# A change to a kernel

A Trainium2 kernel in raw Bass. Each change is traced through the code before it is run; then its result is given, and at the end why.

## The inputs

From the reference program:

~~~python
kernel_name = 'mk_xattn_ffn_d2_seqx_r8_ec6e37'
~~~

The reference program's inputs, by name, type and shape:

~~~text
x: float32 [4, 512, 128]
ctx_1024: float32 [4, 154, 128]
mask_BxS2_if0: int32 [4, 154]
L0_xattn_Wk: float32 [128, 128]
L0_xattn_bk: float32 [128]
L0_xattn_Wv: float32 [128, 128]
L0_xattn_bv: float32 [128]
L0_xattn_Wq: float32 [128, 128]
L0_xattn_bq: float32 [128]
L0_xattn_Woff: float32 [80, 128]
L0_xattn_boff: float32 [80]
L0_xattn_Wo: float32 [128, 128]
L0_xattn_bo: float32 [128]
L0_ffn_gate_w: float32 [32, 128]
L0_ffn_w1: float32 [32, 128, 96]
L0_ffn_w3: float32 [32, 128, 96]
L0_ffn_w2: float32 [32, 96, 128]
L0_ffn_e_bias: float32 [32]
L1_xattn_Wq: float32 [16, 128, 8]
L1_xattn_bq: float32 [16, 8]
L1_xattn_Wk: float32 [16, 128, 8]
L1_xattn_bk: float32 [16, 8]
L1_xattn_Wv: float32 [16, 128, 8]
L1_xattn_bv: float32 [16, 8]
L1_xattn_gamma: float32 [128]
L1_xattn_beta: float32 [128]
L1_ffn_gate_W: float32 [8, 128]
L1_ffn_W_gate: float32 [8, 512, 128]
L1_ffn_W_up: float32 [8, 512, 128]
L1_ffn_W_down: float32 [8, 128, 512]
~~~

## The kernel

This version passes the check below. Parts that the changes do not touch are left out, as marked.

~~~python
import math
from collections import namedtuple
from contextlib import ExitStack
import concourse.bass as bass
from concourse import mybir
F32 = mybir.dt.float32
F32R = mybir.dt.float32r
BF16 = mybir.dt.bfloat16
I32 = mybir.dt.int32
U32 = mybir.dt.uint32
ALU = mybir.AluOpType
ACT = mybir.ActivationFunctionType
AX_X = mybir.AxisListType.X
P = 128
B, S, D = 4, 512, 128
M = 154
H, HD = 16, 8
NK = 5
QT = S // P
GH = 4
NG = H // GH
HK = H * NK
CW = 162
E0, I0, K0 = 32, 96, 4
# ... lines 25 to 30 left out
TOKENS = B * S
# ... lines 32 to 41 left out
HALVES = (slice(0, 2), slice(2, 4))
# ... lines 43 to 56 left out
POST_USES = ("ctxT", "y", "xnT", "lg", "rank")
T0 = K0 * TOKENS // P + E0
REGION = TOKENS + P
# ... lines 60 to 69 stand in the diff
CHUNKS = F1D // P
TILES = K1 * TOKENS // P + E1 - 1
PAD_ROW = K1 * TOKENS
SCALED_RESULTS = ((2, (0, 1)), (3, (0, 1)))
GATHERED = [16 * K0 * B] * QT + [0] * 2
SCATTERED = [16 * K0 * NT // 2] * 2 + [0]
# ... lines 76 to 109 left out
EXPERT_LOADS = 8
# ... lines 111 to 113 left out
TABLE_IN_RANGE = "the tile table is made on the chip: row sums of tile counts bounded by the shapes, and an expert held to the last one"
Norm = namedtuple("Norm", "st mv var log rstd shift")
_OUTS = [((B, S, D), "float32")]
class Steps:
    def __init__(self, eng, sem):
        self.eng, self.sem, self.n = eng, sem, 0
    def tick(self, ins):
        self.n += 1
        return ins.then_inc(self.sem, 1)
# ... lines 123 to 125 left out
    def link(self, ins):
        self.tick(ins)
        self.settle()
def seq_kernel(nc, a, out):
    ctx = ExitStack()
    with ctx:
# ... lines 132 to 136 left out
        index = nc.dram_tensor("index", [2, HK, S], BF16).ap()
        xs = nc.dram_tensor("xs", [XS_ROWS, D], F32).ap()
# ... lines 139 to 142 left out
        pcol = sb("pcol", [P, 8 + GH])
# ... lines 144 to 170 left out
        irow = sb("irow", [P, P])
# ... lines 172 to 175 left out
        ebase = sb("ebase", [P, E0])
        cx = sb("cx", [D, B, CW])
        XR = sb("XR", [P, NT, D])
# ... lines 179 to 185 left out
        efill = sb("efill", [P, E0])
        efilli = sb("efilli", [1, E0], I32)
        nil = sb("nil", [P, D])
# ... lines 189 to 225 left out
        rsc = ssb("rsc", [P, QT, E0])
# ... lines 227 to 230 left out
        roh = ssb("roh", [P, QT, K0, E0])
        rtmp = ssb("rtmp", [P, QT, K0, E0])
        rmask = ssb("rmask", [P, QT + 1, E0], BF16)
        rsum = ssb("rsum", [P, 2, QT])
# ... lines 235 to 238 left out
        Kbd = ksb("Kbd", [P, B, NG, GH, 160], F32R)
        Kb2 = ksb("Kb2", [P, B, NG, P], F32R)
# ... lines 241 to 245 left out
        psb = lambda name, shape, dt=F32: sb(name, shape, dt, p_ctx)
        tn = psb("tn", [P, 4, E0])
# ... lines 248 to 253 stand in the diff
            khi = sb("khi", [P, 2 * B, NG // 2, M], F32R, key_ctx)
        x0 = psb("x0", [P, XB0, D])
        x0h = psb("x0h", [D, 2, 2 * P], F32R)
        x0l = psb("x0l", [D, 2, 2 * P], F32R)
        s0 = psb("s0", [P, 2, 2, I0])
# ... lines 259 to 265 stand in the diff
            w0r = sb("w0r", [D, E0 * 2 * I0], F32, raw_ctx)
        w0l = psb("w0l", [D, E0 * 2 * I0], F32R)
        wd0 = psb("wd0", [I0, E0 * D])
# ... lines 269 to 273 left out
        yb = asb("yb", [P, 2, QT, K0, D])
# ... lines 275 to 380 left out
        def _(sp):
            sp.dma_start(XR[:, 0:QT], a["x"][0:1].rearrange("a (t p) d -> p (a t) d", p=P)).then_inc(s["consts_in"], 16)
# ... lines 383 to 388 left out
            for dst_, src in consts:
                sp.dma_start(dst_, src).then_inc(s["consts_in"], 16)
# ... lines 391 to 395 left out
            for dst_, src in late:
                sp.dma_start(dst_, src).then_inc(s["late_in"], 16)
            sp.wait_ge(s["consts_made"], 2)
            spare = xs[E0 * REGION:E0 * REGION + E0 * P].rearrange("(c p) d -> p c d", p=P)
            def load_experts(n):
                cols = slice(n * E0 * 2 * I0 // EXPERT_LOADS, (n + 1) * E0 * 2 * I0 // EXPERT_LOADS)
                down = slice(n * E0 * D // EXPERT_LOADS, (n + 1) * E0 * D // EXPERT_LOADS)
                rows = slice(n * E0 // EXPERT_LOADS, (n + 1) * E0 // EXPERT_LOADS)
                sp.dma_start(w0r[:, cols], a["w0"][:, cols]).then_inc(s["experts0_in"], 16)
                sp.dma_start(wd0[:, down], a["wd0"][:, down]).then_inc(s["experts0_in"], 16)
                sp.dma_start(spare[:, rows], nil[:].unsqueeze(1).to_broadcast([P, E0 // EXPERT_LOADS, D])).then_inc(s["fill_out"], 16)
            def store_index(b):
                sp.wait_ge(s["index_ready"], b + 1)
                sp.dma_start(index[b % 2], ibf[:]).then_inc(s["index_out"], 16)
            def spread(g):
                b, n = divmod(g, STEPS)
                if n == 0:
                    sp.wait_ge(s["index_out"], 16 * (b + 1))
                if g >= SLOTS_OH:
                    sp.wait_ge(s["g_ps"], g - SLOTS_OH + 1)
                rows = index[b % 2, GH * n:GH * n + GH]
                landed = s["oh_in%d" % (g % SLOTS_OH)]
                sp.dma_start(oh[:, g % SLOTS_OH, 0:GH, :], rows.unsqueeze(0).to_broadcast([P, GH, S])).then_inc(landed, 16)
                sp.dma_start(oh[:, g % SLOTS_OH, GH, :], rows.unsqueeze(0).to_broadcast([P // GH, GH, S])).then_inc(landed, 16)
            store_index(0)
            for g in range(ALL_STEPS):
                b, n = divmod(g, STEPS)
                if n == INDEX_STEP and b + 1 < B:
                    store_index(b + 1)
# ... lines 425 to 446 stand in the diff
                sp.wait_ge(s["x0_ps"], m - XPAIRS + 1)
                for i in (2 * m, 2 * m + 1):
                    load_tile(i)
            def store_rows(b):
                sp.wait_ge(s["xn3_ready"], b + 1)
                if b:
                    sp.wait_ge(s["xrows_out"], 16 * b)
                sp.dma_start(xrows[b * S:(b + 1) * S].rearrange("(t p) d -> p t d", p=P), xn3[:, b % 2]).then_inc(s["xrows_out"], 16)
            sp.wait_ge(s["y0_ps"], PAIRS)
            sp.wait_ge(s["x2_ready"], 1)
            sp.dma_start(wg1r[:], a["wg1"]).then_inc(s["expert_in"], 16)
            sp.dma_start(wu1r[:], a["wu1"]).then_inc(s["expert_in"], 16)
            for b in range(B - 1):
                store_rows(b)
            sp.wait_ge(s["ot_ps"], B * NG)
            sp.wait_ge(s["ot_ev"], B * NG)
            sp.dma_start(wd1[:], a["wd1"]).then_inc(s["expert_in"], 16)
            store_rows(B - 1)
            for j in range(YBUFS):
                sp.wait_ge(s["scattered%d" % j], SCATTERED[j] + 16 * len(range(j, TILES, YBUFS)))
            results = zrows[0:PAD_ROW].rearrange("(k c p) d -> p k c d", k=K1, p=P)
            for b in range(B):
                sp.dma_start(zb[:, b, 0], results[:, 0, b * QT:(b + 1) * QT]).then_inc(s["z_in%d" % b], 16)
            for b in range(B):
                sp.wait_ge(s["x_sum"], b + 1)
                sp.dma_start(out[b:b + 1].rearrange("a (t p) d -> p (a t) d", p=P), XR[:, b * QT:(b + 1) * QT])\
                  .then_inc(s["out_in"], 16)
            sp.wait_ge(s["out_in"], 16 * B)
        @block.gpsimd
        def _(pool):
            pool.memset(nil[:], 0.0).then_inc(s["consts_made"], 1)
# ... lines 478 to 482 left out
            def prep(b, n):
# ... lines 484 to 489 left out
                if n == 3:
                    if b == 0:
                        pool.wait_ge(s["late_in"], 16 * N_LATE)
                        pool.tensor_copy(irowb[:], irow[:]).then_inc(s["consts_made"], 1)
                        pool.tensor_copy(upperb[:], upper[:]).then_inc(s["consts_made"], 1)
                        pool.memset(onesb[:], 1.0).then_inc(s["consts_made"], 1)
                        for i in range(2):
                            pool.tensor_scalar(bmask[:, i], bqk1[:, i], pcol[:, 3 + i:4 + i], None, ALU.mult).then_inc(s["consts_made"], 1)
                    pool.wait_ge(s["xn0_ready"], b + 1)
                    rows = XR[:, b * QT:(b + 1) * QT]
                    pool.tensor_tensor(rows, rows, bo[:].unsqueeze(1).to_broadcast([P, QT, D]), ALU.add).then_inc(s["bias_added"], 1)
                for i, (at, _, ch) in enumerate(table_slots(b, 11, 13)):
                    if n == at:
# ... lines 503 to 506 left out
                        pool.tensor_tensor(tabr, tabf, tt[:, 0, ch], ALU.subtract).then_inc(s["tab_split"], 1)
                        pool.wait_ge(s["tab_split"], 2 * b + i + 1)
                        c.link(pool.tensor_copy(tt[:, 1, ch], tabr))
                        pool.tensor_tensor(tt[:, 2, ch], tabr, tt[:, 1, ch], ALU.subtract).then_inc(s["tab_ready"], 1)
# ... lines 511 to 563 left out
            for n in range(QT * K0):
                scatter_rows(B - 1, n)
            for z in (V2d[:], NMp[:]):
                pool.memset(z, 0.0).then_inc(s["zeros_made"], 1)
# ... lines 568 to 573 stand in the diff
            def gather_results(b, n):
                if b:
                    pool.wait_ge(s["x2_ready"], b)
                t = n // 2
                for k in range(n % 2 * 2, n % 2 * 2 + 2):
                    pool.indirect_dma_start(yb[:, b % 2, t, k, :], None, ys[:],
                                            bass.IndirectOffsetOnAxis(ap=yrow0[:, QT * b + t, k:k + 1], axis=0))\
                        .then_inc(s["gathered%d" % t], 16)
            def add_results(b, n):
                y = yb[:, b % 2]
                if n < 2:
                    half = slice(2 * n, 2 * n + 2)
                    for t in (2 * n, 2 * n + 1):
                        pool.wait_ge(s["gathered%d" % t], 16 * K0 * (b + 1))
# ... lines 588 to 590 left out
                else:
                    c.link(pool.tensor_tensor(y[:, :, 0], y[:, :, 0], y[:, :, 1], ALU.add))
                    rows = XR[:, b * QT:(b + 1) * QT]
                    pool.tensor_tensor(rows, rows, y[:, :, 0], ALU.add).then_inc(s["x2_ready"], 1)
            def add_beta(b):
                rows = XR[:, b * QT:(b + 1) * QT]
                pool.wait_ge(s["xn2_ready"], b + 1)
                pool.tensor_tensor(rows, rows, beta[:].unsqueeze(1).to_broadcast([P, QT, D]), ALU.add).then_inc(s["beta_added"], 1)
            def add_attention(b):
                rows = XR[:, b * QT:(b + 1) * QT]
# ... lines 601 to 605 left out
                pool.tensor_tensor(rows, rows, att[:, b % 2], ALU.add).then_inc(s["x3_ready"], 1)
            def split_expert(n):
# ... lines 608 to 615 left out
                pool.tensor_tensor(low[:, cols], raw[:, cols], high[:, cols].bitcast(F32), ALU.subtract).then_inc(s["experts1_split"], 1)
# ... lines 617 to 633 left out
            def gather(i):
                if i >= XBUFS:
                    pool.wait_ge(s["xg_ps"], i - XBUFS + 1)
                pool.indirect_dma_start(xg[:, i % XBUFS, :], None, xrows[:],
                                        bass.IndirectOffsetOnAxis(ap=tok[:, i:i + 1], axis=0)).then_inc(s["gathered%d" % (i % XBUFS)], 16)
# ... lines 639 to 651 left out
        def _(act):
# ... lines 653 to 662 left out
            def prep(b, n):
                rows = XR[:, b * QT:(b + 1) * QT]
                if n == 1:
                    deviation(NA, "0", b + 1)
                if n == 2:
                    norm_apply(NA, rows, xn0, b, "xn0").then_inc(s["xn0_ready"], 1)
# ... lines 669 to 678 left out
            def keys(i):
                act.wait_ge(s["k_ps"], i + 1)
                for j in range(2):
                    g = 2 * (i % 2) + j
                    src, bias = PS[:, KV_BANKS[i % 2], j * 256:j * 256 + M], bqk1[:, 1, g:g + 1]
                    act.activation(ktmp[:, i, j, :], src, ACT.Identity, bias=bias)
                    last = act.activation(khi[:, i, j, :], src, ACT.Identity, bias=bias)
# ... lines 686 to 692 stand in the diff
            def values(b):
                act.wait_ge(s["v_ps"], b + 1)
                act.copy(V1[:, b], PS[:, VALUE_BANKS[b % 2], :]).then_inc(s["v_ev"], 1)
            def post(b, n):
# ... lines 697 to 701 left out
                if n == 14:
                    if b >= 2:
                        act.wait_ge(s["scattered%d" % (b % 2)], 16 * QT * K0 * (b // 2))
# ... lines 705 to 708 left out
                if n == 16:
# ... lines 710 to 714 left out
                    act.activation(rsc[:], rsc[:], ACT.Exp, scale=-1.0).then_inc(s["scored"], 1)
            def last_post():
# ... lines 717 to 721 left out
                for h, ts in enumerate(HALVES):
                    deviation(NB, "1", B + h, ts)
                for h, ts in enumerate(HALVES):
# ... lines 725 to 727 left out
                for h, ts in enumerate(HALVES):
                    act.wait_ge(s["post_ps"], first + 6 + h + 1)
                    lg = PS[:, LG_BANKS[h], ts.start * E0:ts.stop * E0].rearrange("p (t e) -> p t e", e=E0)
# ... lines 731 to 737 stand in the diff
                tail = oh[:, slot, GH, :]
                act.wait_ge(s["oh_in%d" % slot], 32 * (g // SLOTS_OH + 1))
                logs.link(act.activation(tail, tail, ACT.Abs, bias=pcol[:, 1:2], scale=-1.0))
                act.activation(tail, tail, ACT.Relu, bias=pcol[:, 6:7], scale=-1.0).then_inc(s["oh_tail"], 1)
# ... lines 742 to 747 left out
            for g in steps():
# ... lines 749 to 772 left out
                if g >= HIGH_FIRST and (g - HIGH_FIRST) % 3 == 0 and (g - HIGH_FIRST) // 3 < HIGH_PIECES:
                    cols = piece((g - HIGH_FIRST) // 3, HIGH_PIECES)
# ... lines 775 to 788 stand in the diff
                spread_bands(i)
            act.preload_act_table_set("silu_and_others")
# ... lines 791 to 795 left out
            def tail_values(b):
                bank = PS[:, KV_BANKS[b % 2], :]
                act.wait_ge(s["v_ps"], B + b + 1)
                act.wait_ge(s["zeros_made"], 1)
                for j in range(GH):
# ... lines 801 to 806 stand in the diff
                    high_pair(m + 1)
                if m < PAIRS:
# ... lines 809 to 933 left out
        def _(dve):
# ... lines 935 to 954 left out
            def prep(b, n):
                rows = XR[:, b * QT:(b + 1) * QT]
# ... lines 957 to 988 left out
                if n == "floor":
# ... lines 990 to 995 left out
                    dve.tensor_tensor(dxf[:], v0[:], v1[:], ALU.subtract).then_inc(s["index_ready"], 1)
                for i, (at, use, ch) in enumerate(table_slots(b, 11, 13)):
                    if n == at:
# ... lines 999 to 1006 left out
                        dve.tensor_tensor(t4[:, :, :, 1, :], ps[:, 1], t4[:, :, :, 0, :], ALU.subtract).then_inc(s["tab_f"], 1)
# ... lines 1008 to 1024 left out
            def post(b, n):
                rows = XR[:, b * QT:(b + 1) * QT]
                if n == 11:
                    dve.wait_ge(s["post_ps"], post_use(b, "y") + 1)
                    dve.wait_ge(s["bias_added"], b + 1)
                    dve.tensor_tensor(rows, rows, PS[:, 2, :].rearrange("p (t d) -> p t d", t=QT), ALU.add).then_inc(s["post_read"], 1)
# ... lines 1031 to 1047 left out
                if n == 20:
                    with nc.allow_low_precision("sums of zeros and ones, at most one"):
                        dve.reduce_sum(rmask[:, 0:QT, :], roh[:].rearrange("p t k e -> p t e k"), AX_X).then_inc(s["mask_ready"], 1)
# ... lines 1051 to 1057 left out
                if n == 23:
# ... lines 1059 to 1061 left out
                    dve.tensor_tensor(efill[:], efill[:], rank[:, QT, :], ALU.add).then_inc(s["post_read"], 1)
# ... lines 1063 to 1067 left out
            def low_weights(i):
                cols = piece(i, LOW_PIECES)
                dve.wait_ge(s["experts0_high"], HIGH_PIECES)
                dve.tensor_tensor(w0l[:, cols], w0r[:, cols], w0h[:, cols].bitcast(F32), ALU.subtract).then_inc(s["experts0_low"], 1)
            def last_post():
                b, first = B - 1, len(POST_USES) * (B - 1)
                rows = XR[:, b * QT:(b + 1) * QT]
# ... lines 1075 to 1086 left out
                dve.wait_ge(s["scattered%d" % (b % 2)], 16 * QT * K0 * (b // 2))
                for h, ts in enumerate(HALVES):
                    dve.wait_ge(s["rs1"], B + h)
                    for t in range(ts.start, ts.stop):
                        last = dve.tensor_scalar(xn1[:, b % 2, t, :], rows[:, t, :], NB.mv[:, t, 0:1], NB.rstd[:, t:t + 1],
# ... lines 1092 to 1097 stand in the diff
                    c.link(dve.tensor_tensor(rbi[:, ts], rsc[:, ts], eb0[:].unsqueeze(1).to_broadcast([P, 2, E0]), ALU.add))
                    for t in range(ts.start, ts.stop):
# ... lines 1100 to 1105 left out
                    c.link(dve.tensor_tensor(roh[:, ts], irow[:, 0:E0].unsqueeze(1).unsqueeze(1).to_broadcast(shape),
                                             rif[:, ts, 0:K0].unsqueeze(3).to_broadcast(shape), ALU.is_equal))
                def masks(ts):
                    with nc.allow_low_precision("sums of zeros and ones, at most one"):
                        dve.reduce_sum(rmask[:, ts, :], roh[:, ts].rearrange("p t k e -> p t e k"), AX_X).then_inc(s["mask_ready"], 1)
                def rows_of(h, ts):
# ... lines 1112 to 1114 left out
                    c.link(dve.tensor_tensor(rpos[:, ts], rank[:, ts, :], efill[:].unsqueeze(1).to_broadcast([P, 2, E0]), ALU.add))
                    c.link(dve.tensor_tensor(rtmp[:, ts], roh[:, ts], rpos[:, ts].unsqueeze(2).to_broadcast([P, 2, K0, E0]), ALU.mult))
                    c.link(dve.reduce_sum(rowf[:, mine, :], rtmp[:, ts], AX_X))
                    dve.tensor_copy(row0[:, mine, :], rowf[:, mine, :]).then_inc(s["rows_made"], 1)
                    c.tick(dve.tensor_copy(chosen[:, mine, :], rif[:, ts, 0:K0]))
                    return rank
# ... lines 1121 to 1139 stand in the diff
            def peak(q):
                dve.wait_ge(s["sc_raw"], q + 1)
                dve.reduce_max(sm[:, 0, :], sc[:].rearrange("p k q -> p q k"), AX_X).then_inc(s["peak_ready"], 1)
            def share(q):
                dve.wait_ge(s["sc_exp"], q + 1)
                c.link(dve.reduce_sum(sm[:, 1, :], ee[:].rearrange("p k q -> p q k"), AX_X))
                dve.reciprocal(sm[:, 2, :], sm[:, 1, :]).then_inc(s["share_ready"], 1)
            def combine(q):
# ... lines 1148 to 1151 left out
                dve.reduce_sum(ctok[:, :, g * GH * HD:(g + 1) * GH * HD],
                               vv[:, q % 3].rearrange("p (t j) c k s -> p t (j c) (k s)", t=QT), AX_X).then_inc(s["comb_done"], 1)
# ... lines 1154 to 1185 left out
            def one_hot(g):
# ... lines 1187 to 1189 left out
                dve.tensor_scalar(main, main, pcol[:, 0:1], None, ALU.is_equal).then_inc(s["oh_main"], 1)
            for g in range(OH_LEAD):
                one_hot(g)
            for g in steps():
# ... lines 1194 to 1221 left out
                        prep(b, part)
                for b, n in posts:
# ... lines 1224 to 1239 stand in the diff
            c.tick(dve.tensor_scalar(ttab[:, 1:2], ttab[:, 3:4], float(E0 - 1), None, ALU.min))
            c.tick(dve.scalar_tensor_tensor(out=ttab[:, 0:1], in0=pcol[:, 0:1], scalar=float(P), in1=ttab[:, 0:1], op0=ALU.mult, op1=ALU.add))
# ... lines 1242 to 1244 left out
            dve.tensor_copy(tabi[:], PS[0:1, 1, 0:2 * P].rearrange("p (v i) -> p v i", v=2)).then_inc(s["tables_made"], 1)
            ids = chosen[:].rearrange("p t k -> p (t k)")
# ... lines 1247 to 1268 stand in the diff
                if n // 2 == 0:
                    c.link(dve.tensor_tensor(tsel[:, part], ids[:, part].unsqueeze(2).to_broadcast(shape),
                                             irow[:, 0:E0].unsqueeze(1).to_broadcast(shape), ALU.is_equal))
                if n // 2 == 1:
                    c.link(dve.tensor_tensor(tsel[:, part], tsel[:, part], skip.unsqueeze(1).to_broadcast(shape), ALU.mult))
                if n // 2 == 2:
                    c.link(dve.reduce_sum(ids[:, part], tsel[:, part], AX_X))
                if n == 5:
                    dve.tensor_tensor(yrow0[:].rearrange("p t k -> p (t k)"), back, ids, ALU.subtract).then_inc(s["yrows_made"], 1)
            def low_pair(m):
# ... lines 1279 to 1281 left out
                dve.tensor_tensor(x0l[:, m % 2, :], PS[:, 0, 0:2 * P], x0h[:, m % 2, :].bitcast(F32), ALU.subtract).then_inc(s["x0l_ready"], 1)
            low_pair(0)
            for m in range(PAIRS + 2):
                if m + 1 < PAIRS:
                    low_pair(m + 1)
                if m < PAIRS:
                    dve.wait_ge(s["s0_ready"], m + 1)
                    if m >= 2:
# ... lines 1290 to 1295 stand in the diff
                    u = m - 2
                    dve.wait_ge(s["y0_ps"], u + 1)
# ... lines 1298 to 1301 left out
            for t in range(QT):
                if t == 0:
                    dve.wait_ge(s["zeros_made"], 2)
                dve.wait_ge(s["gathered%d" % t], 16 * K0)
# ... lines 1306 to 1313 left out
            def maxima(b, j):
                for n, (kind, g, t) in enumerate(MAX_UNITS):
# ... lines 1316 to 1325 left out
                    dve.reduce_max(nmx[:, t, :], src, AX_X).then_inc(s["mx_used"], 1)
                    if t == QT - 1:
# ... lines 1328 to 1331 left out
                        dve.scalar_tensor_tensor(out=nm[:, :, :, 25], in0=nmx[:], scalar=-1.0, in1=nmh[:].bitcast(F32),
                                                 op0=ALU.mult, op1=ALU.subtract).then_inc(s["nm_ready"], 1)
# ... lines 1334 to 1356 left out
            for r in range(FRONT_FIRST, PERIOD * (B - 1) + BACK_LAST + 1):
# ... lines 1358 to 1367 left out
                for b in reversed(range(B)):
                    q = r - PERIOD * b
                    rows = XR[:, b * QT:(b + 1) * QT]
# ... lines 1371 to 1373 left out
                    if q == -9:
                        if b:
                            dve.wait_ge(s["side_read"], SIDE["xn2T", b - 1, 0] + 1)
                        norm_apply(NA, rows, xn2, "0", B + b + 1).then_inc(s["xn2_ready"], 1)
# ... lines 1378 to 1398 left out
                    if q == 22:
                        if b >= 2:
                            dve.wait_ge(s["xrows_out"], 16 * (b - 1))
                        norm_apply(NC, rows, xn3[:, b % 2], "3", b + 1).then_inc(s["xn3_ready"], 1)
# ... lines 1403 to 1418 left out
            for it in range(SINK):
                if it in SHIFTED:
# ... lines 1421 to 1424 left out
                    dve.tensor_tensor(sR[:], sR[:], over_experts(m), ALU.subtract).then_inc(s["sk_row_in"], 1)
# ... lines 1426 to 1428 left out
                    if it == 0:
                        dve.reduce_max(scol[:, 0, :], sR[:].rearrange("p t e -> p e t"), AX_X).then_inc(s["sk_part_max"], 1)
                        dve.wait_ge(s["columns_turned"], 2)
                        dve.reduce_max(smx[:], PS[0:E1, 0, 0:P], AX_X).then_inc(s["sk_col_max"], 1)
# ... lines 1433 to 1437 left out
                if it == 0:
                    dve.wait_ge(s["sk_col_spread"], 1)
                    dve.tensor_tensor(sQ[:], sR[:], over_tokens(PS[:, 0, P:P + E1]), ALU.subtract).then_inc(s["sk_col_in"], 1)
# ... lines 1441 to 1446 left out
                dve.reduce_sum(scol[:, 5, :], sE[:].rearrange("p t e -> p e t"), AX_X).then_inc(s["sk_part_sum"], 1)
# ... lines 1448 to 1452 left out
                if it in SCALED:
                    dve.wait_ge(s["sk_col_sum"], it + 1)
                    dve.reciprocal(inverse, totals).then_inc(s["sk_col_inv"], 1)
# ... lines 1456 to 1477 left out
            ntile, start = tcnt[:, 0, :], tcnt[:, 1, :]
# ... lines 1479 to 1505 left out
            dve.tensor_tensor(tiles_of[:, :, 2, :], tiles_of[:, :, 0, :],
                              irow[:, 0:K1 * NT].unsqueeze(2).to_broadcast(wide), ALU.mult).then_inc(s["tiles_made"], 1)
# ... lines 1508 to 1523 left out
            def low_rows(i):
# ... lines 1525 to 1527 left out
                dve.tensor_tensor(xgl[:, i % 2, :], PS[:, 0, 0:P], xgh[:, i % 2, :].bitcast(F32), ALU.subtract).then_inc(s["xgl_ready"], 1)
# ... lines 1529 to 1543 left out
            for i in range(B):
                dve.wait_ge(s["z_in%d" % i], 16 * K1)
                scaled = dict(SCALED_RESULTS).get(i, ())
                if scaled:
                    dve.wait_ge(s["z_scaled"], [b for b, _ in SCALED_RESULTS].index(i) + 1)
                rows = XR[:, i * QT:(i + 1) * QT]
                for k in range(K1):
                    if k in scaled:
                        last = dve.tensor_tensor(rows, rows, zb[:, i, k], ALU.add)
                    for t in range(0 if k in scaled else QT):
                        row = i * QT + t
# ... lines 1555 to 1560 left out
        def _(pe):
# ... lines 1562 to 1565 left out
            def prep(b, n):
# ... lines 1567 to 1588 left out
                for at, use, ch in table_slots(b, 10, 12):
                    if n == at:
# ... lines 1591 to 1594 left out
                        for i in range(2):
                            rows = ctail[:, i, :] if ch else cx[:, b, i:i + P]
# ... lines 1597 to 1608 left out
            def keys(i):
                b, n = divmod(i, 2)
                if i == 0:
                    pe.wait_ge(s["vv_used"], ALL_STEPS)
                if i >= 2:
                    pe.wait_ge(s["k_ev"], i - 1)
                for j in range(2):
                    g = 2 * n + j
                    last = pe.matmul(PS[:, KV_BANKS[i % 2], j * 256:j * 256 + M], wk1[:, g * P:(g + 1) * P], cx[:, b, 1:1 + M],
                                     start=True, stop=True)
                last.then_inc(s["k_ps"], 1)
            def values(b):
                if b >= 2:
                    pe.wait_ge(s["v_ev"], b - 1)
                bank = PS[:, VALUE_BANKS[b % 2], :]
                pe.matmul(bank, cx[:, b, 1:1 + P], wv1[:], start=True, stop=False)
                pe.matmul(bank, vrow[:, 1:1 + P], bv1[:], start=False, stop=True).then_inc(s["v_ps"], 1)
# ... lines 1626 to 1659 left out
            def last_post():
# ... lines 1661 to 1671 left out
                for h, ts in enumerate(HALVES):
# ... lines 1673 to 1676 left out
                for h, ts in enumerate(HALVES):
                    pe.wait_ge(s["post_read"], first + 2 + h + 1)
                    for t in range(ts.start, ts.stop):
# ... lines 1680 to 1686 stand in the diff
                    rank = PS[:, RANK_BANKS[h], 0:(QT + 1) * E0].rearrange("p (t e) -> p t e", e=E0)
                    pe.matmul(rank[:, ts.start:end], upperb[:], rmask[:, ts.start:end], start=True, stop=False, skip_group_check=True)
                    for t in range(ts.stop if h else ts.start + 1):
                        at = max(t + 1, ts.start)
# ... lines 1691 to 1701 stand in the diff
                o = PS[:, 5 + g % 2, :]
                if n == 0:
# ... lines 1704 to 1736 left out
                    post(b, n)
            last_post()
            pe.wait_ge(s["table_ready"], 1)
# ... lines 1740 to 1745 stand in the diff
            pe.wait_ge(s["tables_made"], 2)
            pe.wait_ge(s["experts0_high"], HIGH_PIECES)
            pe.wait_ge(s["experts0_low"], LOW_PIECES)
            def turn_pair(m):
# ... lines 1750 to 1752 left out
                for i in (2 * m, 2 * m + 1):
                    last = pe.transpose(PS[:, 0, (i % 2) * P:(i % 2 + 1) * P], x0[:, i % XB0, :], ident[:])
# ... lines 1755 to 1761 left out
            pe.wait_ge(s["k_ev"], 2 * B)
            def experts_of(m):
# ... lines 1764 to 1771 stand in the diff
                if m < PAIRS:
                    pe.wait_ge(s["x0h_ready"], m + 1)
# ... lines 1774 to 1776 left out
                    for i in range(2):
                        xh, xl = x0h[:, m % 2, i * P:(i + 1) * P], x0l[:, m % 2, i * P:(i + 1) * P]
                        o = PS[:, 1 + m % 2, i * 2 * I0:(i + 1) * 2 * I0]
                        w = bass.ds(expert[2 * m + i] * (2 * I0), 2 * I0)
# ... lines 1781 to 1814 left out
            def maxima(b, j):
                for n, (kind, g, t) in enumerate(MAX_UNITS):
                    if n // 2 - 1 != j:
                        continue
# ... lines 1819 to 1825 stand in the diff
                        pe.wait_ge(s["v_ev"], 2 * B)
                    if kind == "turn":
# ... lines 1828 to 1846 left out
            def scores(b, g, part):
                u = NG * b + g
                q = qf[:, b % 2, g, :]
# ... lines 1850 to 1856 stand in the diff
                        last = pe.matmul(PS[:, h - 2, :], Kbd[:, b, g, h, 0:P], q, start=True, stop=True)
                    last.then_inc(s["s_b"], 1)
                    pe.matmul(PS[:, 5, :], Kb2[:, b, g, :], q, start=True, stop=True).then_inc(s["s_c"], 1)
                if part == 1:
                    pe.wait_ge(s["e_b"], u + 1)
                    for h in range(2):
                        last = pe.matmul(PS[:, h, :], Kbd[:, b, g, h, 0:P], q, start=True, stop=True)
# ... lines 1864 to 1983 left out
def _layout(x, ctx_1024, mask_BxS2_if0, **w):
# ... lines 1985 to 2007 left out
    a["irow"] = np.tile(np.arange(P, dtype=f), (P, 1))
# ... lines 2009 to 2044 left out
    a["ebase"] = np.tile(REGION * np.arange(E0, dtype=f), (P, 1))
# ... lines 2046 to 2066 left out
~~~

## The check

Each version is built for the chip and then run in the instruction-level simulator with its race detector on. The run must end, and the outputs must be finite and agree with the reference within bounds. A version can fail by a data race, a semaphore race, a deadlock, NaN or inf, wrong values, a read of memory that it has not written, or a refusal by the build. The simulator fills memory that was never written with NaN and refuses most reads of bytes that still belong to an earlier tile.

## Change 1, to the kernel above

~~~diff
--- before.py
+++ after.py
@@ -60,10 +60,11 @@
 XS_ROWS = E0 * REGION + T0 * P
 PAIRS = T0 // 2
 XPAIRS, YPAIRS = 6, 3
-TAIL_PAIR = 1
+TAIL_PAIR = 8
 KV_BANKS = (7, 5)
 VALUE_BANKS = (6, 4)
 XB0, YB0 = 12, 6
+X0_KEYS = -(-XB0 * D // (NG // 2 * M))
 SHIFTED = (0, 1, 7, 13, 19)
 SCALED = [it for it in range(1, SINK - 1) if it + 1 not in SHIFTED]
 K1 = 2
@@ -248,6 +249,7 @@
         tni = psb("tni", [P, E0], I32)
         tpast = psb("tpast", [P, 2, E0])
         ttab = psb("ttab", [P, 4])
+        tsum = psb("tsum", [P, 2, 16 + E0])
         tabi = psb("tabi", [1, 2, P], I32)
         with ExitStack() as key_ctx:
             ktmp = sb("ktmp", [P, 2 * B, NG // 2, M], F32, key_ctx)
@@ -259,7 +261,7 @@
         h0 = psb("h0", [P, 2, 2, I0])
         hT0 = psb("hT0", [I0, 2, 2 * P])
         y0 = psb("y0", [P, YB0, D])
-        tbelow = psb("tbelow", [P, 2, E0, E0], BF16)
+        apart = psb("apart", [P, 928])
         tsel = psb("tsel", [P, NT * K0, E0])
         w0h = psb("w0h", [D, E0 * 2 * I0], F32R)
         with ExitStack() as raw_ctx:
@@ -425,22 +427,27 @@
                 spread(g)
                 if g in LOAD_STEPS:
                     load_experts(LOAD_STEPS.index(g))
+            def rows_from(i):
+                _, rows = nc.values_load_multi_w_load_instructions(tabi[0:1, 0, i:i + 4], [mybir.EngineType.SP], min_val=0, max_val=XS_ROWS - P,
+                                                                   skip_runtime_bounds_check_because=TABLE_IN_RANGE)
+                return list(rows)
             def load_tile(i):
-                if i % 4 == 0:
-                    _, rows4[:] = nc.values_load_multi_w_load_instructions(tabi[0:1, 0, i:i + 4], [mybir.EngineType.SP], min_val=0, max_val=XS_ROWS - P,
-                                                                              skip_runtime_bounds_check_because=TABLE_IN_RANGE)
+                if i % 4 == 0 and i:
+                    rows4[:] = rows_from(i)
                 sp.dma_start(x0[:, i % XB0, :], xs[bass.ds(rows4[i % 4], P)]).then_inc(s["tile_in%d" % (i % XB0 // 2)], 16)
             sp.wait_ge(s["tables_made"], 1)
-            for e in range(0, E0 // 2, 4):
-                _, rows = nc.values_load_multi_w_load_instructions(efilli[0:1, e:e + 4], [mybir.EngineType.SP], min_val=0, max_val=XS_ROWS - P)
+            for e in range(0, E0, 4):
+                _, rows = nc.values_load_multi_w_load_instructions(efilli[0:1, e:e + 4], [mybir.EngineType.SP], min_val=0, max_val=XS_ROWS - P,
+                                                                   skip_runtime_bounds_check_because=TABLE_IN_RANGE)
                 for row in rows:
                     sp.dma_start(xs[bass.ds(row, P)], nil[:]).then_inc(s["fill_out"], 16)
+            sp.wait_ge(s["tables_made"], 2)
+            rows4 = rows_from(0)
             sp.wait_ge(s["fill_out"], 16 * (E0 + EXPERT_LOADS))
+            sp.wait_ge(s["key_sums"], 2 * X0_KEYS)
+            sp.wait_ge(s["kbd_ready"], X0_KEYS)
             for j in range(2):
                 sp.wait_ge(s["scattered%d" % j], SCATTERED[j])
-            sp.wait_ge(s["tables_made"], 2)
-            sp.wait_ge(s["kbd_ready"], 4 * B)
-            rows4 = []
             for i in range(XB0):
                 load_tile(i)
             for m in range(XPAIRS, PAIRS):
@@ -568,6 +575,11 @@
             for b in range(B):
                 pool.tensor_copy(ctailp[:, b].rearrange("p (j r) -> p j r", j=GH),
                                  cx[:, b, P + 1:P + 33].unsqueeze(1).to_broadcast([D, GH, 32])).then_inc(s["tails"], 1)
+            pads = Kb2[:].rearrange("p b g (j m) -> p (b g j) m", j=GH)
+            pool.memset(pads[:, :, M - P:].bitcast(F32), 0.0).then_inc(s["zeros_made"], 1)
+            pool.wait_ge(s["key_sums"], 4 * B)
+            pool.wait_ge(s["kbd_ready"], 2 * B)
+            pool.tensor_copy(pads[:, :, 0:M - P], Kbd[:].rearrange("p b g j m -> p (b g j) m")[:, :, P:M].bitcast(F32)).then_inc(s["zeros_made"], 1)
             pool.wait_ge(s["yrows_made"], 1)
             for j in range(YB0 // 2):
                 pool.wait_ge(s["tile_out%d" % j], 16 * (PAIRS // YPAIRS))
@@ -686,7 +698,7 @@
                 last.then_inc(s["k_ev"], 1)
             def spread_bands(i):
                 b, gs_ = i // 2, slice(i % 2 * 2, i % 2 * 2 + 2)
-                act.wait_ge(s["key_sums"], i + 1)
+                act.wait_ge(s["key_sums"], 2 * i + 1)
                 for j in range(GH // 2, GH):
                     last = act.mul(Kbd[:, b, gs_, j, 0:M], ktmp[:, i], pcol[:, 8 + j:9 + j])
                 last.then_inc(s["kbd_ready"], 1)
@@ -731,7 +743,7 @@
                     logs.link(act.activation(rsc[:, ts], lg, ACT.Exp, scale=-1.0))
                     logs.link(act.activation(rsc[:, ts], rsc[:, ts], ACT.Ln, bias=pcol[:, 6:7]))
                     act.activation(rsc[:, ts], rsc[:, ts], ACT.Exp, scale=-1.0).then_inc(s["scored"], 1)
-                for i in range(3):
+                for i in range(6):
                     keys(i)
             def tail_one_hot(g):
                 slot = g % SLOTS_OH
@@ -775,14 +787,9 @@
                     act.wait_ge(s["experts0_in"], 32 * EXPERT_LOADS)
                     act.copy(w0h[:, cols], w0r[:, cols]).then_inc(s["experts0_high"], 1)
             last_post()
-            keys(3)
-            act.wait_ge(s["tables_made"], 1)
-            for e in range(E0 // 2, E0, 4):
-                _, rows = nc.values_load_multi_w_load_instructions(efilli[0:1, e:e + 4], [mybir.EngineType.Activation], min_val=0,
-                                                                   max_val=XS_ROWS - P, skip_runtime_bounds_check_because=TABLE_IN_RANGE)
-                for row in rows:
-                    act.dma_start(xs[bass.ds(row, P)], nil[:]).then_inc(s["fill_out"], 16)
-                i = (e - E0 // 2) // 4 + 4
+            for b in range(2):
+                values(b)
+            for i in (6, 7):
                 keys(i)
                 values(i - 4)
             for i in range(2 * B):
@@ -801,6 +808,8 @@
                     w = slice(32 * j, 32 * j + 32)
                     last = act.copy(V2d[w, b, :, w], bank[w].rearrange("p (g j c) -> p g j c", g=NG, j=GH)[:, :, j, :])
                 last.then_inc(s["v_ev"], 1)
+            act.wait_ge(s["key_sums"], 4 * B)
+            act.wait_ge(s["kbd_ready"], 2 * B)
             high_pair(0)
             for m in range(PAIRS + 3):
                 if m + 1 < PAIRS:
@@ -1092,6 +1101,7 @@
                                                  ALU.subtract, ALU.mult)
                     last.then_inc(s["xn1_ready"], 1)
                 low_weights(0)
+                c.tick(dve.memset(tsum[:], 0.0))
                 def chosen_experts(h, ts):
                     shape = [P, 2, K0, E0]
                     dve.wait_ge(s["scored"], B + h)
@@ -1121,19 +1131,22 @@
                 chosen_experts(0, HALVES[0])
                 masks(HALVES[0])
                 chosen_experts(1, HALVES[1])
+                masks(HALVES[1])
                 rows_of(0, HALVES[0])
-                masks(HALVES[1])
                 rank = rows_of(1, HALVES[1])
                 c.link(dve.tensor_tensor(efill[:], efill[:], rank[:, QT, :], ALU.add))
                 dve.tensor_copy(efilli[:], efill[0:1]).then_inc(s["tables_made"], 1)
-            def last_shares():
+            def last_shares(n):
                 b = B - 1
                 w = w0all[:, b * QT:(b + 1) * QT, :]
-                c.link(dve.tensor_tensor(rtmp[:], roh[:], rsc[:].unsqueeze(2).to_broadcast([P, QT, K0, E0]), ALU.mult))
-                c.link(dve.reduce_sum(w, rtmp[:], AX_X))
-                c.link(dve.reduce_sum(rsum[:, 0, :], w, AX_X))
-                c.link(dve.reciprocal(rsum[:, 1, :], rsum[:, 0, :]))
-                c.tick(dve.tensor_tensor(w, w, rsum[:, 1, :].unsqueeze(2).to_broadcast([P, QT, K0]), ALU.mult))
+                if n == 0:
+                    c.link(dve.tensor_tensor(rtmp[:], roh[:], rsc[:].unsqueeze(2).to_broadcast([P, QT, K0, E0]), ALU.mult))
+                if n == 1:
+                    c.link(dve.reduce_sum(w, rtmp[:], AX_X))
+                if n == 2:
+                    c.link(dve.reduce_sum(rsum[:, 0, :], w, AX_X))
+                    c.link(dve.reciprocal(rsum[:, 1, :], rsum[:, 0, :]))
+                    c.link(dve.tensor_tensor(w, w, rsum[:, 1, :].unsqueeze(2).to_broadcast([P, QT, K0]), ALU.mult))
             def products(points):
                 return dve.reduce_sum(pkr[:, points].rearrange("p k s q -> p (k s q)"),
                                       pk[:, points].rearrange("p k s q c -> p (k s q) c"), AX_X)
@@ -1224,16 +1237,17 @@
                     post(b, n)
             last_post()
             ntile, skip, ends = tn[:, 1, :], tn[:, 2, :], tn[:, 3, :]
-            c.tick(dve.tensor_tensor(tbelow[:, 0], irow[:, 0:E0].unsqueeze(1).to_broadcast([P, E0, E0]),
-                                     irow[:, 0:E0].unsqueeze(2).to_broadcast([P, E0, E0]), ALU.is_le))
-            c.link(dve.tensor_tensor(tn[:, 0, :], efill[:], ebase[:], ALU.subtract))
-            c.link(dve.tensor_scalar(tni[:], tn[:, 0, :], float(P - 1), None, ALU.add))
+            counts, sums = tsum[:, 0], tsum[:, 1]
+            c.link(dve.scalar_tensor_tensor(out=tni[:], in0=efill[:], scalar=float(P - 1), in1=ebase[:], op0=ALU.add, op1=ALU.subtract))
             c.link(dve.tensor_scalar(tni[:], tni[:], 7, None, ALU.logical_shift_right))
-            c.link(dve.tensor_copy(ntile, tni[:]))
-            c.tick(dve.tensor_scalar(skip, ntile, -float(P), float(REGION), ALU.mult, ALU.add))
-            c.link(dve.tensor_tensor(tbelow[:, 1], tbelow[:, 0], ntile.unsqueeze(1).to_broadcast([P, E0, E0]), ALU.mult))
-            c.link(dve.reduce_sum(ends, tbelow[:, 1], AX_X))
-            c.link(dve.tensor_scalar(tpast[:, 0, :], ends, pcol[:, 0:1], None, ALU.is_le))
+            c.link(dve.tensor_copy(counts[:, 16:], tni[:]))
+            c.tick(dve.tensor_copy(ntile, counts[:, 16:]))
+            c.tick(dve.tensor_scalar(skip, counts[:, 16:], -float(P), float(REGION), ALU.mult, ALU.add))
+            for n in range(5):
+                done, more = tsum[:, n % 2], tsum[:, 1 - n % 2]
+                c.link(dve.tensor_tensor(more[:, 16:], done[:, 16:], done[:, 16 - 2 ** n:16 + E0 - 2 ** n], ALU.add))
+            c.tick(dve.tensor_copy(ends, sums[:, 16:]))
+            c.link(dve.tensor_scalar(tpast[:, 0, :], sums[:, 16:], pcol[:, 0:1], None, ALU.is_le))
             c.link(dve.tensor_tensor(tpast[:, 1, :], tpast[:, 0, :], skip, ALU.mult))
             c.tick(dve.reduce_sum(ttab[:, 3:4], tpast[:, 0, :], AX_X))
             c.link(dve.reduce_sum(ttab[:, 0:1], tpast[:, 1, :], AX_X))
@@ -1247,22 +1261,17 @@
             back = rowf[:].rearrange("p t k -> p (t k)")
             c.link(dve.tensor_tensor(ends, ends, ntile, ALU.subtract))
             c.link(dve.scalar_tensor_tensor(out=skip, in0=ends, scalar=-float(P), in1=ebase[:], op0=ALU.mult, op1=ALU.add))
-            last_shares()
             for i in range(1, LOW_PIECES):
                 low_weights(i)
-            c.link(dve.memset(Kb2[:].bitcast(F32), 0.0))
             for i in range(2 * B):
                 b, gs_ = i // 2, slice(i % 2 * 2, i % 2 * 2 + 2)
                 band = lambda cols, n: pcol[:, 8:8 + n].unsqueeze(1).unsqueeze(3).to_broadcast([P, 2, n, cols])
                 dve.wait_ge(s["k_ev"], i + 1)
                 dve.scalar_tensor_tensor(out=ktmp[:, i], in0=khi[:, i].bitcast(F32), scalar=pcol[:, 4:5], in1=ktmp[:, i],
                                          op0=ALU.mult, op1=ALU.add).then_inc(s["key_sums"], 1)
-                dve.wait_ge(s["key_sums"], i + 1)
+                dve.wait_ge(s["key_sums"], 2 * i + 1)
                 dve.tensor_tensor(Kbd[:, b, gs_, 0:GH // 2, 0:M], ktmp[:, i].unsqueeze(2).to_broadcast([P, 2, GH // 2, M]),
-                                  band(M, GH // 2), ALU.mult)
-                dve.tensor_tensor(Kb2[:, b, gs_, :].rearrange("p g (j m) -> p g j m", j=GH)[:, :, :, 0:M - P],
-                                  ktmp[:, i, :, P:M].unsqueeze(2).to_broadcast([P, 2, GH, M - P]), band(M - P, GH), ALU.mult)\
-                   .then_inc(s["kbd_ready"], 1)
+                                  band(M, GH // 2), ALU.mult).then_inc(s["key_sums"], 1)
             def result_rows(n):
                 part = slice(n % 2 * (NT * K0 // 2), (n % 2 + 1) * (NT * K0 // 2))
                 shape = [P, NT * K0 // 2, E0]
@@ -1290,6 +1299,8 @@
                         dve.wait_ge(s["hT0_ps"], m - 1)
                     up = PS[:, 1 + m % 2, 0:4 * I0].rearrange("p (i v f) -> p i v f", i=2, v=2)[:, :, 1]
                     dve.tensor_tensor(h0[:, m % 2], s0[:, m % 2], up, ALU.mult).then_inc(s["h0_ready"], 1)
+                if 4 <= m < 4 + 2 * 3 and m % 2 == 0:
+                    last_shares((m - 4) // 2)
                 if 16 <= m < 16 + 2 * 6 and m % 2 == 0:
                     result_rows((m - 16) // 2)
                 if m >= 2:
@@ -1680,7 +1691,6 @@
                         last = pe.matmul(PS[:, LG_BANKS[h], t * E0:(t + 1) * E0], xn1T[:, t * P:(t + 1) * P], gw0[:], start=True, stop=True)
                     last.then_inc(s["post_ps"], 1)
                 keys(0)
-                keys(1)
                 for h, ts in enumerate(HALVES):
                     pe.wait_ge(s["mask_ready"], B + h)
                     end = QT + 1 if h else ts.stop
@@ -1691,11 +1701,8 @@
                         last = pe.matmul(rank[:, at:end], onesb[:], rmask[:, t:t + 1, :].to_broadcast([P, end - at, E0]), start=False,
                                          stop=(t == (ts.stop if h else ts.start + 1) - 1), skip_group_check=True)
                     last.then_inc(s["post_ps"], 1)
-                for i in (2, 3):
+                for i in range(1, 6):
                     keys(i)
-                for i in (4, 5):
-                    keys(i)
-                    values(i - 4)
             def sample(g):
                 b, n = divmod(g, STEPS)
                 slot = g % SLOTS_OH
@@ -1740,6 +1747,8 @@
             for v in range(2):
                 last = pe.transpose(PS[0:1, 1, v * P:(v + 1) * P], ttab[:, v:v + 1], ident[:])
             last.then_inc(s["columns_turned"], 1)
+            for b in range(2):
+                values(b)
             for i in (6, 7):
                 keys(i)
                 values(i - 4)
@@ -1764,8 +1773,8 @@
                 _, e = nc.values_load_multi_w_load_instructions(tabi[0:1, 1, 2 * m:2 * m + 4], [mybir.EngineType.PE], min_val=0, max_val=E0 - 1,
                                                               skip_runtime_bounds_check_because=TABLE_IN_RANGE)
                 return list(e)
+            expert = experts_of(0)
             turn_pair(0)
-            expert = experts_of(0)
             for m in range(PAIRS + 2):
                 if m + 1 < PAIRS:
                     turn_pair(m + 1)
@@ -1819,7 +1828,8 @@
                     u = N_MAX * b + n
                     bank = MAX_BANKS[u % 2]
                     if n == 0:
-                        pe.wait_ge(s["kbd_ready"], 4 * B)
+                        pe.wait_ge(s["key_sums"], 4 * B)
+                        pe.wait_ge(s["kbd_ready"], 2 * B)
                     if u >= 2:
                         pe.wait_ge(s["mx_used"], u - 1)
                     elif u == 0:
@@ -1850,7 +1860,7 @@
                 if part == 0:
                     pe.wait_ge(s["mx_used"], N_MAX * b + MAX_UNITS.index(("turn", g, 0)) + 1)
                     if u == 0:
-                        pe.wait_ge(s["k_ev"], 2 * B)
+                        pe.wait_ge(s["zeros_made"], 4)
                     if u:
                         pe.wait_ge(s["ot_ev"], u)
                     for h in range(2, 4):
~~~

### Trace

1. Hunks in order.
- Constants: `TAIL_PAIR` 1 to 8, new `X0_KEYS`.
- Memory: `tsum` [P,2,48] added before `key_ctx`; `tbelow` replaced by the unused `apart` [P,928].
- SP: all 32 fills on its queue, `rows4 = rows_from(0)` earlier, waits on `key_sums` and `kbd_ready` at `X0_KEYS`.
- Pool: `Kb2` pads zeroed and copied from `Kbd`, `zeros_made` up to 4.
- ACT: `spread_bands` waits `2 * i + 1`; six keys in `last_post`; fills removed; `values(0)`, `values(1)` moved; two waits before `high_pair(0)`.
- DVE: `tsum` memset; `masks` for half 1 earlier; `last_shares(n)` in three parts; prefix sum replaces `tbelow`; `Kb2` writes gone; second increment of `key_sums`.
- PE: keys and values reordered (banks 7/5, 6/4), `experts_of(0)` first, waits in `maxima` and `scores` altered.

2. Space and addresses. `tsum` adds 96 words per partition; `tbelow` was 2·32·32 bf16 = 1024 words, `apart` is 928. The net is 0, and `tsel`, `w0h` and everything later keep their addresses. Only the tensors from `tabi` to `y0` move, by 96 words. Nothing printed touches `apart`.

3. Does `x0` land on keys still in use? With NG//2 = 2, one key slot is 2·154 = 308 words. `x0` is 12·128 = 1536 words at the base of `ktmp`, and X0_KEYS = ceil(1536/308) = 5 covers 1540. SP waits `key_sums` >= 10 and `kbd_ready` >= 5. On DVE, trip i makes `key_sums` 2i+1 and then 2i+2, so 10 is the end of trip 4, both reads of `ktmp[:, 4]` included. ACT increments `kbd_ready` once per `spread_bands(i)`, so 5 is also trip 4. Slots 5 to 7 start at word 1540, past `x0`. The two SP waits suffice.

4. What about the tensors behind `x0`? `x0h` is words 1536 to 2047, on slots 4 to 6; `x0l` is 2048 to 2559, on slots 6, 7 and the first 96 words of `khi`. `s0`, `h0`, `hT0`, `y0` run to 4608, on `khi` (ends at 4928). ACT writes `x0h` only after `act.wait_ge(s["key_sums"], 4 * B)`, value 16, the last DVE access. DVE writes `x0l` from `x0h`; its wait is among lines left out, but it needs `x0h` and so sits behind the same chain. `h0` needs `s0_ready`, made by the same chain. No early writer appears.

5. Semaphore counts. `kbd_ready` now has ACT alone: 8 increments, and every waiter asks 2·B = 8 or 5. `key_sums` ends at 16 and the waits ask 16, 10 or odd 2i+1. For i=0 the wait is 1, for i=3 it is 7, for i=7 it is 15, each the completion of the sum of slot i. One engine makes all of them, in order. `zeros_made`: V2d 1, NMp 2, pads 3, copy 4, all Pool. ACT's wait 1 and DVE's wait 2 keep their meaning, and PE's wait 4 is the copy.

6. Values and legality of the pads. `Kb2` seen as (b g j) m has m = 32; 26 to 31 are zeroed, 0 to 25 come from `Kbd` columns 128 to 153. The removed DVE write was `ktmp` times the band of j, the same product that `Kbd` holds. The output is F32R, the input an F32 bitcast, SBUF on both sides, so Pool may do it. Memset and copy write disjoint bytes. `Kbd` halves j 0,1 are complete at `key_sums` 16, j 2,3 at `kbd_ready` 8; Pool waits for both. PE reads `Kb2` after `zeros_made` 4; the dropped `k_ev` wait stands earlier on PE as `pe.wait_ge(s["k_ev"], 2 * B)`.

7. Cross-engine order for a deadlock. PE: key 0, ranks, keys 1 to 5, table transposes, values 0, 1, key 6, value 2, key 7, value 3. ACT: keys 0 to 5, values 0, 1, key 6, value 2, key 7, value 3. The sequences match. PE key 4 waits `k_ev` 3 and key 6 waits 5, both earlier on ACT. PE value 2 waits `v_ev` 1. The ranks wait `mask_ready`, which needs `scored`, issued by ACT before its first key. The transposes wait for DVE tables, which need no key. DVE's key loop needs `k_ev` 8, which ACT reaches without waiting on DVE keys. Pool's new waits follow the `tails` copies. No cycle forms.

8. Could the earlier mask spoil a rank? `masks(HALVES[1])` writes rows 2:4 of `rmask`, while half 0 reads `ts.start:end` = 0:2. Half 1 waits `mask_ready` B+1. Disjoint rows, same counts.

9. Prefix sum. Counts sit at 16 to 47 with zeros at 0 to 15 of both buffers, from the ticked memset that later `c.link` calls settle. Trip n=0 writes buffer 1 with shift 1, n=1 buffer 0 with shift 2, n=2 buffer 1, n=3 buffer 0, n=4 buffer 1 with shift 16, reading 0:32. `sums` is buffer 1. Shifts 1+2+4+8+16 cover 31 predecessors, so the sums are inclusive, as `is_le` over `tbelow` was. `ntile` and `skip` read buffer 0 before n=1 overwrites it, and the link of n=0 settles them. The folded `efill + 127 - ebase` stays an exact integer below 2^24.

10. Fills. SP issues 32 plus 8 from the expert loads, and waits 16·40 = `16 * (E0 + EXPERT_LOADS)`. `rows4` is bound after `tables_made` 2 and before any `load_tile`; i=0 uses it, i=4 refills it. Removed ACT reads leave no waiter.

11. `last_shares` at m = 4, 6, 8 reads `roh` and `rsc` later than before. Are those bytes still held? Where `ssb` tensors lie against `Kbd`, `Kb2` and the `psb` group is in lines left out. Previously `tbelow`, and ungated ACT keys, wrote up to the start of `tsel` before or beside this work, so a passing version excludes that range. `tsel` is first written at m = 16, after m = 8. `Kbd` and `Kb2` used to be written after these shares and now come before, which the printed lines cannot fully settle. The same holds for what the early `tsum` memset may cover. `w0all` is printed as needed only at the gathers, after the pair loop.

12. `TAIL_PAIR` 8 is inside PAIRS = 48; both engines take the same constant, and `maxima` waits `v_ev` 2·B. PSUM banks 6 and 4 for values 0, 1 are taken later than before; values 2 and 3 still wait on their evacuation. The unseen bank uses of the pair loop stay unjudged.

13. Weighing: no printed line yields a fault. The riskiest new access is the SP load into `x0` while keys 5 to 7 are in use, closed by `sp.wait_ge(s["key_sums"], 2 * X0_KEYS)` with `kbd_ready` at 5. The residual risk is a hidden overlay of `roh` or `tsum`. The forecast is that the version passes.

Verdict before the run: it passes the check (chance of passing: 77 in 100).

### Result

The version passed the check. It also gave the right result on a Trainium2 chip.

## Why change 1 passed

A near version failed with a semaphore race:

~~~text
SemaphoreRace: SP (I-605) waits for semaphore $179 kbd_ready >= 13, which can be met by DVE (I-6008) (incremented it to 1), DVE (I-6012) (incremented it to 2), Activation (I-3670) (incremented it to 3), Activation (I-3673) (incremented it to 4), DVE (I-6016) (incremented it to 5), Activation (I-3676) (incremented it to 6), DVE (I-6020) (incremented it to 7), Activation (I-3679) (incremented it to 8), DVE (I-6024) (incremented it to 9), Activation (I-3682) (incremented it to 10), DVE (I-6028) (incremented it to 11), Activation (I-3685) (incremented it to 12), DVE (I-6032) (incremented it to 13) and also by DVE (I-6008) (incremented it to 1), DVE (I-6012) (incremented it to 2), Activation (I-3 [cut]
~~~

From that version to this one (the hunks that bear on the fault; one other is left out):

~~~diff
--- before.py
+++ after.py
@@ -445,5 +445,6 @@
             rows4 = rows_from(0)
             sp.wait_ge(s["fill_out"], 16 * (E0 + EXPERT_LOADS))
-            sp.wait_ge(s["kbd_ready"], 2 * B + X0_KEYS)
+            sp.wait_ge(s["key_sums"], 2 * X0_KEYS)
+            sp.wait_ge(s["kbd_ready"], X0_KEYS)
             for j in range(2):
                 sp.wait_ge(s["scattered%d" % j], SCATTERED[j])
@@ -577,5 +578,6 @@
             pads = Kb2[:].rearrange("p b g (j m) -> p (b g j) m", j=GH)
             pool.memset(pads[:, :, M - P:].bitcast(F32), 0.0).then_inc(s["zeros_made"], 1)
-            pool.wait_ge(s["kbd_ready"], 4 * B)
+            pool.wait_ge(s["key_sums"], 4 * B)
+            pool.wait_ge(s["kbd_ready"], 2 * B)
             pool.tensor_copy(pads[:, :, 0:M - P], Kbd[:].rearrange("p b g j m -> p (b g j) m")[:, :, P:M].bitcast(F32)).then_inc(s["zeros_made"], 1)
             pool.wait_ge(s["yrows_made"], 1)
@@ -697,5 +699,5 @@
             def spread_bands(i):
                 b, gs_ = i // 2, slice(i % 2 * 2, i % 2 * 2 + 2)
-                act.wait_ge(s["key_sums"], i + 1)
+                act.wait_ge(s["key_sums"], 2 * i + 1)
                 for j in range(GH // 2, GH):
                     last = act.mul(Kbd[:, b, gs_, j, 0:M], ktmp[:, i], pcol[:, 8 + j:9 + j])
@@ -807,5 +809,6 @@
                     last = act.copy(V2d[w, b, :, w], bank[w].rearrange("p (g j c) -> p g j c", g=NG, j=GH)[:, :, j, :])
                 last.then_inc(s["v_ev"], 1)
-            act.wait_ge(s["kbd_ready"], 4 * B)
+            act.wait_ge(s["key_sums"], 4 * B)
+            act.wait_ge(s["kbd_ready"], 2 * B)
             high_pair(0)
             for m in range(PAIRS + 3):
@@ -1267,7 +1270,7 @@
                 dve.scalar_tensor_tensor(out=ktmp[:, i], in0=khi[:, i].bitcast(F32), scalar=pcol[:, 4:5], in1=ktmp[:, i],
                                          op0=ALU.mult, op1=ALU.add).then_inc(s["key_sums"], 1)
-                dve.wait_ge(s["key_sums"], i + 1)
+                dve.wait_ge(s["key_sums"], 2 * i + 1)
                 dve.tensor_tensor(Kbd[:, b, gs_, 0:GH // 2, 0:M], ktmp[:, i].unsqueeze(2).to_broadcast([P, 2, GH // 2, M]),
-                                  band(M, GH // 2), ALU.mult).then_inc(s["kbd_ready"], 1)
+                                  band(M, GH // 2), ALU.mult).then_inc(s["key_sums"], 1)
             def result_rows(n):
                 part = slice(n % 2 * (NT * K0 // 2), (n % 2 + 1) * (NT * K0 // 2))
@@ -1826,5 +1829,6 @@
                     bank = MAX_BANKS[u % 2]
                     if n == 0:
-                        pe.wait_ge(s["kbd_ready"], 4 * B)
+                        pe.wait_ge(s["key_sums"], 4 * B)
+                        pe.wait_ge(s["kbd_ready"], 2 * B)
                     if u >= 2:
                         pe.wait_ge(s["mx_used"], u - 1)
~~~

The easiest place to break was SP's load into `x0` while late keys still use `ktmp`. `x0` takes 12·128 = 1536 words at the base of `ktmp`, and five slots of 2·154 = 308 words make 1540, so `X0_KEYS` = 5 is right.

SP must know that both engines are past slot 4. `sp.wait_ge(s["key_sums"], 2 * X0_KEYS)` asks 10, DVE's second increment of trip 4. `sp.wait_ge(s["kbd_ready"], X0_KEYS)` asks 5, ACT's fifth. Each semaphore has one incrementing engine, so each value names one instruction.

In the near version DVE and ACT both incremented `kbd_ready`, and SP waited for `2 * B + X0_KEYS` = 13 of 16. The message's first list reaches 13 with seven DVE and six Activation increments, and says that others can meet the wait too, so the checker refuses it. That rule comes from the message. By the code's arithmetic any 13 of 8+8 hold at least five from each engine, so the bytes were likely safe there (not run on a chip).

The kernel before the change also mixed the two engines on `kbd_ready`, but SP asked `4 * B` = 16, all the increments, which only one set can meet. The change moves DVE's increment to `key_sums` and turns ACT's wait into `2 * i + 1`, so each sum keeps its own value.

The trace in hindsight. The forecast was right. Steps 3 and 5 decided it: slot sizes, waits of 10 and 5, and "`kbd_ready` now has ACT alone".

Step 11 is false in "`w0all` is printed as needed only at the gathers": the only printed use is in `last_shares`, and its readers are left out. It also misses that `low_weights(i)` now runs before the shares.

Step 12 says "both engines take the same constant", but no printed line uses `TAIL_PAIR`; that is a guess. Step 4 rests on a left-out wait for `x0l`.

The simulator pass settles, for that check, the doubts about overlays under `roh`, `rsc` and `tsum` and about the PSUM banks in the pair loop. The chip result adds only that the output was right there.

To carry over. When a change lowers a wait on a semaphore that two engines increment to less than all the increments, check whether different mixes can reach the value, even if every mix would protect the bytes; if they can, give each engine its own semaphore and recount every wait on both.
